# A change to a kernel

A Trainium2 kernel in raw Bass. Each change is traced through the code before it is run; then its result is given, and at the end why.

## The kernel

This version passes the check below. Parts that the changes do not touch are left out, as marked.

~~~python
from contextlib import ExitStack
import numpy as np
import concourse.bass as bass
from concourse import mybir
F32 = mybir.dt.float32
I32 = mybir.dt.int32
BF16 = mybir.dt.bfloat16
ACT = mybir.ActivationFunctionType
ALU = mybir.AluOpType
AX = mybir.AxisListType
P = 128
BATCH, SEQ, DIM = 16, 64, 128
TOKENS = BATCH * SEQ
TILES = TOKENS // P
HEADS, HEAD_DIM = 16, 8
HALF = 512
PK_HEADS, PK_KEYS, PK_TOP = 8, 32, 4
PK_EXPERTS = 128
PK_GROUPS = 2 * PK_HEADS
PK_FAR = PK_EXPERTS // PK_KEYS
AE, AE_HID = 8, 64
FE, FE_HID, FE_TOP = 16, 64, 4
PAIRS = FE // 2 + 1
L_HEADS, L_DIM = 2, 64
KEYS = 2 * SEQ
HIDDEN, RANK = 512, 16
CHUNKS = HIDDEN // P
EPS = 1e-5
MASKED = -1e30
SCALE8 = float(HEAD_DIM ** -0.5)
V_COLS = 32
RING_K, RING_Q, RING_V = 4, 8, 5
PAIRS_H = HEADS // 2
POOL_HEADS = 12
PACK = [
    ("ident", P), ("w1t", P), ("w2t", P), ("ones", P),
    ("rows", 5 * P),
    ("pk_wq", 2 * P), ("pk_bq", 2), ("pk_gamma", 1), ("pk_beta", 1), ("pk_keys", 2 * P),
    ("pk_group", 32), ("pk_mean", P), ("pk_down", P), ("pk_up", P),
    ("a1_q", P), ("a1_k", P), ("a1_v", P), ("a1_o", P), ("head_rows", HEADS),
    ("r_w1", AE_HID), ("r_g", 1), ("r_b", 1), ("r_w2", AE),
    ("e_qb", AE), ("e_kb", AE), ("e_vb", AE * AE), ("e_ob", P),
    ("e_q", AE * P), ("e_k", AE * P), ("e_v", AE * P), ("e_o", AE * P),
    ("a2_q", P), ("a2_qp", P), ("a2_k", P), ("a2_kp", P), ("a2_v", P), ("a2_o", P),
    ("cosq", SEQ), ("sinq", SEQ), ("cosk", SEQ), ("sink", SEQ),
    ("f_gate", FE), ("f_w1", PAIRS * P), ("f_w3", PAIRS * P), ("f_w2", PAIRS * P),
    ("x_g", 1), ("x_b", 1), ("l_g", 1), ("l_b", 1), ("q_gamma", 1), ("k_gamma", 1),
    ("l3_q", P), ("l3_kv", 2 * P), ("l3_o", P),
    ("b_fc", HIDDEN), ("b_proj", CHUNKS * P), ("b_v", P), ("b_ut", HIDDEN), ("b_fb", RANK), ("b_gate", 1),
]
OFFSET, _at = {}, 0
for _name, _width in PACK:
    OFFSET[_name] = (_at, _width)
    _at += _width
PACK_COLS = _at
GROUPS = ["rows", "pk_up", "head_rows", "e_ob", "e_o", "sink", "f_w2", "b_gate"]
def group_ends():
    return [OFFSET[name][0] + OFFSET[name][1] for name in GROUPS]
def build(nc, d_x, d_ctx, d_ctxt, d_pack, d_gates, d_qpos, d_kpos, d_mask, d_keep, d_out, layers=8):
    ctx = ExitStack()
    with ctx:
        def sb(name, cols, dt=F32):
            return ctx.enter_context(nc.sbuf_tensor(name, [P, cols], dt))
        def sem(name):
            return ctx.enter_context(nc.semaphore(name))
        bank = [ctx.enter_context(nc.psum_tensor(f"bank{i}", [P, HALF], F32)) for i in range(8)]
        pack = sb("pack", PACK_COLS)
        def W(name, a=0, n=None, rows=P):
            at, width = OFFSET[name]
            return pack[0:rows, at + a:at + a + (width if n is None else n)]
        X = sb("X", TOKENS)
        H = sb("H", TOKENS)
        HT = sb("HT", TOKENS)
        CT = sb("ctxT", TOKENS)
        KBD = sb("KBD", RING_K * 2 * HEADS * SEQ)
        SCR = sb("scratch", 16384)
        VM = sb("VM", RING_V * 2 * PAIRS_H * V_COLS)
        QT = sb("QT", RING_Q * P)
        KT = sb("KT", RING_Q * P)
        PB = sb("probs", 2 * HEADS * SEQ)
        PTB = sb("probsT", 2 * HEADS * SEQ)
        OTB = sb("heads_outT", 2 * P)
        gates_in = sb("gates_in", 8)
        gate = sb("gate", 8)
        stats = sb("stats", TILES * 6)
        mv = sb("mean_var", TILES * 2)
        var_eps = sb("var_eps", TILES)
        rstd = sb("rstd", TILES)
        neghalf = sb("neghalf", 2 * P)
        rowmax = sb("rowmax", HEADS)
        rsum = sb("rsum", 2 * HEADS)
        qpos = sb("qpos", TILES, I32)
        qposf = sb("qposf", TILES)
        kpos = PB[:, 0:TILES * SEQ].bitcast(I32)
        mask = PB[:, TILES * SEQ:2 * TILES * SEQ].bitcast(I32)
        keep = sb("keep", SEQ, I32)
        ND = QT[:, 0:TILES * SEQ]
        MADD = QT[:, TILES * SEQ:2 * TILES * SEQ]
        small = sb("small", 512)
        GATES = sb("expert_gates", TILES * AE)
        GT = H[0:AE, :]
        OB = sb("out_bias", P)
        Xt = X[:, :].rearrange("p (t d) -> p t d", t=TILES)
        Ht = H[:, :].rearrange("p (t d) -> p t d", t=TILES)
        Ct = QT[:, :].rearrange("p (t d) -> p t d", t=TILES)
        KBDu = KBD[:, :].rearrange("p (u b h k) -> p u b h k", u=RING_K, b=2, h=HEADS)
        VMu = VM[:, :].rearrange("p (u b j c) -> p u b j c", u=RING_V, b=2, j=PAIRS_H)
        MV = mv[:, :].rearrange("p (t c) -> p t c", c=2)
        STATS = stats[:, :].rearrange("p (t c) -> p t c", c=6)
        ident = W("ident")
        row_at = {"b0": 0, "b3": P, "rb1": 2 * P, "rb2": 3 * P}
        in_x = sem("in_x")
        in_ctx = sem("in_ctx")
        in_small = sem("in_small")
        in_pack = [sem(f"in_pack_{g}") for g in GROUPS]
        layer_end = sem("layer_end")
        own = {e: sem(f"own_{e}") for e in ("vector", "pool", "scalar")}
        zeroed = sem("zeroed")
        consts = sem("consts")
        gate_ready = sem("gate_ready")
        var_ready = sem("var_ready")
        rstd_ready = sem("rstd_ready")
        normed = sem("normed")
# ... lines 124 to 128 left out
        class Order:
            def __init__(self, eng, name):
                self.eng, self.sem, self.n = eng, own[name], 0
            def mark(self, ins):
                ins.then_inc(self.sem, 1)
                self.n += 1
            def settle(self):
                self.eng.wait_ge(self.sem, self.n)
            def link(self, ins):
                self.mark(ins)
                self.settle()
        def end_layer(eng, k):
            eng.drain().then_inc(layer_end, 1)
            eng.wait_ge(layer_end, 5 * (k + 1))
        first_use = {0: (0,), 1: (1,), 2: (2,), 3: (3, 4), 4: (5,), 5: (6,), 6: (7,)}
        def norm_vector(v, order, src, dst, n):
            for t in range(TILES):
                order.mark(v.bn_stats(STATS[:, t, :], src(t)))
            order.settle()
            for t in range(TILES):
                last = v.bn_aggr(MV[:, t, :], STATS[:, t, :])
            last.then_inc(var_ready, 1)
            v.wait_ge(rstd_ready, n + 1)
            for t in range(TILES):
                v.tensor_scalar(dst(t), src(t), MV[:, t, 0:1], rstd[:, t:t + 1], ALU.subtract, ALU.mult)\
                    .then_inc(normed, 1)
        def norm_pool(g, order, n):
            g.wait_ge(var_ready, n + 1)
            order.link(g.tensor_scalar(var_eps[:, :], MV[:, :, 1], EPS, None, ALU.add))
            g.tensor_tensor(rstd[:, :], var_eps[:, :], neghalf[:, 0:TILES], ALU.pow).then_inc(rstd_ready, 1)
        def turn_tensor(pe, src, norm_n, banks=(0, 1)):
            for t in range(TILES):
                pe.wait_ge(normed, TILES * norm_n + t + 1)
                ins = pe.transpose(bank[banks[t // 4]][:, P * (t % 4):P * (t % 4) + P], src(t), ident)
                if t % 4 == 3:
                    ins.then_inc(turned, 1)
        def turn_scalar(a, n, banks=(0, 1)):
            for j in range(2):
                a.wait_ge(turned, 2 * n + j + 1)
                a.copy(HT[:, HALF * j:HALF * j + HALF], bank[banks[j]][:, :]).then_inc(ht_ready, 1)
        def x_tile(t):
            return Xt[:, t, :]
        def h_tile(t):
            return Ht[:, t, :]
        def ht(t, n=1):
            return HT[:, P * t:P * (t + n)]
        def add_to_x(v, k, half, src):
            xs = X[:, HALF * half:HALF * half + HALF]
            return v.scalar_tensor_tensor(xs, src, gate[:, k:k + 1], xs, ALU.mult, ALU.add)
        CS = small[:, 0:BATCH]
        CSB = SCR[:, 0:TOKENS]
        def l0x_vector(v, o):
            v.wait_ge(in_ctx, 16)
            o.link(v.tensor_reduce(CS, CT[:, :].rearrange("p (b s) -> p b s", b=BATCH), AX.X, ALU.add))
            v.tensor_scalar(CSB.rearrange("p (b s) -> p b s", b=BATCH),
                            CS[:, :, None].to_broadcast([P, BATCH, SEQ]), 1.0 / SEQ, None, ALU.mult)\
                .then_inc(ctx_mean, 1)
            v.wait_ge(in_x, 16)
            norm_vector(v, o, x_tile, h_tile, 0)
            v.wait_ge(gate_ready, 1)
            for j in range(2):
                v.wait_ge(l0_out, j + 1)
                add_to_x(v, 0, j, bank[2 + j][:, :])
        def l0x_tensor(pe):
            pe.wait_ge(in_pack[0], 16)
            turn_tensor(pe, h_tile, 0)
            pe.wait_ge(ctx_mean, 1)
            for t in range(TILES):
                pe.wait_ge(ht_ready, t // 4 + 1)
                out = bank[2 + t // 4][:, P * (t % 4):P * (t % 4) + P]
                pe.matmul(out, ht(t), W("w1t"), start=True, stop=False)
                pe.matmul(out, CSB[:, P * t:P * t + P], W("w2t"), start=False, stop=False)
                ins = pe.matmul(out, W("ones", rows=1), W("rows", row_at["b0"], P, rows=1), start=False, stop=True)
                if t % 4 == 3:
                    ins.then_inc(l0_out, 1)
# ... lines 204 to 236 left out
        def l0f_keys_vector(v, o):
            v.tensor_tensor(keysq, W("pk_keys"), W("pk_keys"), ALU.mult).then_inc(pk_keysq, 1)
            v.wait_ge(pk_keysum, 1)
            v.tensor_scalar(knorm, bank[2][:, 0:2 * PK_KEYS], 1e-24, None, ALU.max).then_inc(pk_keyn2, 1)
        def l0f_spread_keys_vector(v):
            v.wait_ge(pk_keyr, 1)
            shape = [P, 4, 2 * PK_KEYS]
            v.tensor_tensor(keybd.rearrange("p (h k) -> p h k", h=4), W("pk_keys").rearrange("p (h k) -> p h k", h=4),
                            knorm[:, None, :].to_broadcast(shape), ALU.mult).then_inc(pk_keyready, 1)
        def l0f_vector(v, o):
            norm_vector(v, o, x_tile, h_tile, 1)
# ... lines 248 to 283 left out
            for step in range(TILES + 2):
# ... lines 285 to 297 left out
                if 0 <= t < TILES:
# ... lines 299 to 308 left out
                    v.tensor_tensor(p0nt[:, t], first[:, :, 0:PK_FAR],
                                    near[:, :, None].to_broadcast([P, PK_HEADS, PK_FAR]), ALU.mult).then_inc(pk_p0, 1)
                    o.mark(v.tensor_reduce(farw[:, t:t + 1], rem, AX.X, ALU.add))
                t = step - 2
# ... lines 313 to 404 left out
        def l0f_pool(g, o):
# ... lines 406 to 409 left out
            for step in range(TILES + 1):
# ... lines 411 to 415 left out
                if 0 <= t < TILES:
# ... lines 417 to 421 left out
                    g.tensor_tensor(pw[:, t % 2], p0nt[:, t][:, :, :, None].to_broadcast(shape),
                                    second[:, :, None, :].to_broadcast(shape), ALU.mult).then_inc(pk_pw, 1)
                    position_mask_pool(g, t)
        a_proj, a_q, a_k, a_v = sem("a_proj"), sem("a_q"), sem("a_k"), sem("a_v")
# ... lines 426 to 435 left out
        class Attention:
            def __init__(self, first, experts, tiles_before, gate_k, wq, wk, wv, wo, self_kv, rope=False, biased=False,
                         keys=None):
                self.first, self.experts, self.n = first, experts, experts * TILES
                self.tiles_before, self.gate_k = tiles_before, gate_k
                self.wq, self.wk, self.wv, self.wo = wq, wk, wv, wo
                self.self_kv, self.rope, self.biased, self.keys = self_kv, rope, biased, keys
# ... lines 443 to 447 left out
        S_BANK, PT_BANK, O_BANK, PJ_BANK, Y_BANK = (0, 1), (2, 3), 4, (5, 6), 7
        PROJECTED = cross1.n + moe.n
# ... lines 450 to 527 left out
        def attend_scalar(a, A, steps=None):
            for s in steps or range(A.n + lead_pv + 1):
                i = s - 1
                if 0 <= i < A.n:
# ... lines 532 to 534 left out
                    if not A.rope:
# ... lines 536 to 543 left out
                        else:
                            a.copy(KT[:, q0:q0 + P], pj[:, 0:P]).then_inc(a_k, 1)
                            a.mul(QT[:, q0:q0 + P], pj[:, P:2 * P], SCALE8).then_inc(a_q, 1)
                    if A.rope:
                        a.wait_ge(rope_k, 2)
# ... lines 549 to 566 left out
                if 0 <= i < A.n:
                    g = A.first + i
                    for half in range(2):
# ... lines 570 to 572 left out
                        at = 1024 * (g % 2) + HALF * half
                        a.copy(PTB[:, at:at + HALF], bank[PT_BANK[half]][:, :]).then_inc(a_pt[half], 1)
                i = s - lead_pv
                if 0 <= i < A.n:
                    g = A.first + i
                    a.wait_ge(a_pv, g + 1)
                    if g >= 2:
                        a.wait_ge(a_out, g - 1)
                    a.copy(OTB[:, P * (g % 2):P * (g % 2) + P], bank[O_BANK][:, 0:P]).then_inc(a_ots, 1)
                i = s - lead_s
                if 0 <= i < A.n:
# ... lines 584 to 668 left out
        def l1x_vector(v, o):
            norm_vector(v, o, x_tile, h_tile, 2)
            attend_vector(v, o, cross1)
        def l1x_pool(g, o):
            norm_pool(g, o, 2)
            attend_pool(g, cross1)
        bias_heads = bias1.rearrange("p t h k -> p h t k")
        def position_bias_scalar(a):
            for h in range(HEADS):
                ins = a.mul(bias_heads[:, h], ND.rearrange("p (t k) -> p t k", t=TILES),
                            float(np.float32((2.0 ** (-8.0 / HEADS)) ** (h + 1))))
            ins.then_inc(a_sloped, 1)
        def position_mask_pool(g, t):
            g.tensor_tensor(bias1[:, t], bias1[:, t],
                            MADD[:, SEQ * t:SEQ * t + SEQ][:, None, :].to_broadcast([P, HEADS, SEQ]), ALU.add)
# ... lines 684 to 692 left out
        def pick(v, o, logits, n, top, sub_sem, exp_sem, out, buf):
# ... lines 694 to 699 left out
            o.mark(v.tensor_tensor(mt, lt, m8t[:, :, top - 1:top].to_broadcast([P, TILES, n]), ALU.is_ge))
            v.tensor_tensor(et, lt, m8t[:, :, 0:1].to_broadcast([P, TILES, n]), ALU.subtract).then_inc(sub_sem, 1)
            v.wait_ge(exp_sem, 1)
            o.settle()
# ... lines 704 to 707 left out
        def l1f_vector(v, o):
            norm_vector(v, o, x_tile, h_tile, 3)
            v.tensor_scalar(qb_scaled[:, :], W("e_qb"), SCALE8, None, ALU.mult).then_inc(r_ob, 1)
            v.wait_ge(r_h, 1)
            norm_vector(v, o, lambda t: bank[2][:, AE_HID * t:AE_HID * (t + 1)],
                        lambda t: r1[:, AE_HID * t:AE_HID * (t + 1)], 4)
            v.wait_ge(r_logits, 1)
            gt = GATES[:, :].rearrange("p (t e) -> p t e", t=TILES)
            pick(v, o, bank[3][:, 0:TILES * AE].rearrange("p (t e) -> p t e", t=TILES), AE, 2, r_sub, r_exp, gt,
                 (lg, lge, msk, m8)).then_inc(r_gates, 1)
            v.wait_ge(r_gates, 1)
            attend_vector(v, o, moe)
# ... lines 720 to 753 left out
        def l1f_scalar(a):
            turn_scalar(a, 3)
            a.wait_ge(r_turned, 1)
            a.copy(OB[0:AE, :], bank[7][0:AE, 0:P]).then_inc(r_ready, 1)
            a.wait_ge(r_ob, 1)
            attend_scalar(a, moe, range(0, 2))
            for j in range(2):
                a.wait_ge(r_turned, j + 2)
                a.activation(r1t[:, HALF * j:HALF * j + HALF], bank[j][0:AE_HID, :], ACT.Relu,
                             bias=W("r_b", rows=AE_HID), scale=W("r_g", rows=AE_HID)).then_inc(r_relu, 1)
            a.wait_ge(r_sub, 1)
            a.activation(lge, lge, ACT.Exp).then_inc(r_exp, 1)
            for j in range(2):
                a.wait_ge(r_gt, j + 1)
                a.copy(GT[0:AE, HALF * j:HALF * j + HALF], bank[(4, 7)[j]][0:AE, :]).then_inc(r_ready, 1)
            attend_scalar(a, moe, range(2, moe.n + lead_pv + 1))
        rp, rp_a, rp_b = sem("rp"), sem("rp_a"), sem("rp_b")
# ... lines 771 to 785 left out
        def l2x_vector(v, o):
            norm_vector(v, o, x_tile, h_tile, 5)
            for r in range(4):
# ... lines 789 to 794 left out
                def by_batch(x):
                    return x.rearrange("p (b s) -> p b s", b=8)
# ... lines 797 to 799 left out
                v.tensor_tensor(by_batch(t_sin[:, at:at + HALF]), by_batch(bank[3 + 2 * (r % 2)][:, :]),
                                W(f"sin{src}")[:, None, :].to_broadcast(shape), ALU.mult).then_inc(rp_b, 1)
            attend_vector(v, o, cross2)
        def l2x_pool(g, o):
            norm_pool(g, o, 5)
            for r in range(4):
                g.wait_ge(rp_b, r + 1)
                at = HALF * (r % 2)
                dst, ready = (KT, rope_k) if r < 2 else (QT, rope_q)
                g.tensor_tensor(dst[:, at:at + HALF], t_cos[:, at:at + HALF], t_sin[:, at:at + HALF], ALU.add)\
                    .then_inc(ready, 1)
            attend_pool(g, cross2)
# ... lines 812 to 815 left out
        silu = SCR[:, 9216:10240]
        gated = SCR[:, 10240:11264]
        comb = SCR[:, 12288:13312].rearrange("p (t e) -> p t e", t=TILES)
        flg, fle, fmk, fm8 = SCR[:, 13312:13440], SCR[:, 13440:13568], SCR[:, 13568:13696], SCR[:, 13696:13760]
        flg3 = flg.rearrange("p (t e) -> p t e", t=TILES)
        f_part = SCR[:, 13760:13824].bitcast(BF16).rearrange("p (t e) -> p t e", t=TILES)
        comb_b = SCR[:, 11264:11776].bitcast(BF16)
        pick_three = PB[:, 0:HALF].bitcast(BF16)
        f_pick, f_w = sem("f_pick"), sem("f_w")
        pick_row = KT
        def l2f_vector(v, o):
            o.mark(v.memset(SCR[:, 12288:13312], 0.0))
            o.mark(v.tensor_copy(KT[:, :].rearrange("p (r c) -> p r c", c=SEQ),
                                 ident[:, 0:BATCH, None].to_broadcast([P, BATCH, SEQ])))
            o.settle()
            three = ident[:, 0:3 * 32].rearrange("p (k r) -> p r k", k=3)[:, 0:FE, :]
            o.link(v.tensor_reduce(flg[:, 0:FE], three, AX.X, ALU.add))
            v.tensor_copy(pick_three.rearrange("p (r c) -> p r c", c=SEQ),
                          flg[:, 0:FE, None].to_broadcast([P, FE, SEQ])).then_inc(f_pick, 1)
            norm_vector(v, o, x_tile, h_tile, 6)
            v.wait_ge(f_pick, 1)
            v.wait_ge(f_logits, 1)
            pick(v, o, bank[2][:, 0:TILES * FE].rearrange("p (t e) -> p t e", t=TILES), FE, FE_TOP, f_sub, f_exp,
                 flg3, (flg, fle, fmk, fm8)).then_inc(f_w, 1)
            v.wait_ge(f_w, 1)
            for k_ in range(2):
                o.link(v.tensor_copy(f_part, flg3))
                o.mark(v.tensor_copy(comb[:, :, 32 * k_:32 * k_ + FE], f_part))
                o.link(v.tensor_tensor(flg3, flg3, f_part, ALU.subtract))
            v.tensor_copy(comb[:, :, 64:64 + FE], flg3).then_inc(f_comb, 1)
            for r in range(2 * PAIRS):
                e, half = r // 2, r % 2
                at = HALF * (r % 2)
                dst = act_t[:, e, HALF * half:HALF * half + HALF]
                shared = e == PAIRS - 1
                v.wait_ge(f_silu, r + 1)
                g_ = dst if shared else gated[:, at:at + HALF]
                ins = v.tensor_tensor(g_, bank[2 + r % 2][:, :], silu[:, at:at + HALF], ALU.mult)
                ins.then_inc(f_gated, 1)
                if not shared:
                    v.wait_ge(f_gated, r + 1)
                    v.tensor_tensor(dst, bank[4 + r % 2][:, :], g_, ALU.mult).then_inc(f_act, 1)
            v.wait_ge(in_ctx, 32)
            norm_vector(v, o, lambda t: Ct[:, t, :], lambda t: h3[:, t, :], 7)
            for j in range(2):
                v.wait_ge(f_out, j + 1)
                add_to_x(v, 5, j, bank[6 + j][:, :])
# ... lines 863 to 900 left out
        def l2f_scalar(a):
# ... lines 902 to 904 left out
            for j in range(2):
                a.wait_ge(f_ct, j + 1)
                a.copy(comb_b[:, HALF * j:HALF * j + HALF], bank[6 + j][:, :]).then_inc(f_ctr, 1)
            for r in range(2 * PAIRS):
                at = HALF * (r % 2)
# ... lines 910 to 914 left out
                a.activation(silu[:, at:at + HALF], bank[r % 2][:, :], ACT.Silu).then_inc(f_silu, 1)
        cat_t = SCR[:, 0:2048].rearrange("p (b j) -> p b j", b=BATCH)
        qq = SCR[:, 2048:3072]
        kk = SCR[:, 3072:5120]
        vv = SCR[:, 5120:7200].rearrange("p (b h c) -> p b h c", b=BATCH, h=L_HEADS)
        kt3 = SCR[:, 7200:9248].rearrange("p (b j) -> p b j", b=BATCH)
        pp = SCR[:, 9248:11296]
        ptt = SCR[:, 11296:13344].rearrange("p (h t q) -> p h t q", h=L_HEADS, t=TILES)
        h2 = SCR[:, 13344:14368].rearrange("p (t d) -> p t d", t=TILES)
        h3 = SCR[:, 14368:15392].rearrange("p (t d) -> p t d", t=TILES)
        sq3 = KBD[:, 0:3072]
        ss = KBD[:, 3072:3120]
        ssc = KBD[:, 3120:3168]
        rr = KBD[:, 3168:3216]
        madd3 = KBD[:, 3216:3472]
        qt3 = KBD[:, 3584:4608]
        on3 = KBD[:, 4608:5632]
        ot3 = KBD[:, 5632:6656]
        max3 = KBD[:, 6656:6672]
        inv3 = KBD[:, 6672:6688]
        l_cat, l_q, l_kv, l_qq, l_kk, l_sq, l_rn = (sem("l_cat"), sem("l_q"), sem("l_kv"), sem("l_qq"), sem("l_kk"),
                                                     sem("l_sq"), sem("l_rn"))
        l_inv, l_kn = sem("l_inv"), sem("l_kn")
        l_qkn, l_turn, l_qkt, l_s, l_sub, l_exp = (sem("l_qkn"), sem("l_turn"), sem("l_qkt"), sem("l_s"), sem("l_sub"),
                                                   sem("l_exp"))
        l_pt, l_ptt, l_o, l_on, l_ot, l_ots, l_y, l_mask = (sem("l_pt"), sem("l_ptt"), sem("l_o"), sem("l_on"),
                                                            sem("l_ot"), sem("l_ots"), sem("l_y"), sem("l_mask"))
        def l3x_vector(v, o):
            norm_vector(v, o, x_tile, h_tile, 8)
            v.wait_ge(normed, 9 * TILES)
            norm_vector(v, o, h_tile, lambda t: h2[:, t, :], 9)
            m3 = madd3.rearrange("p (h j) -> p h j", h=L_HEADS)
            o.link(v.memset(madd3, 0.0))
            for h in range(L_HEADS):
                ins = v.tensor_scalar(m3[0:BATCH, h, 0:SEQ], keep[0:BATCH, :], 0.0, MASKED, ALU.is_equal, ALU.mult)
            ins.then_inc(l_mask, 1)
            o.mark(v.memset(vv[:, :, :, L_DIM:L_DIM + 1], 1.0))
            v.wait_ge(l_qq, 2)
            o.link(v.tensor_tensor(sq3[:, 0:1024], qq, qq, ALU.mult))
            o.mark(v.tensor_reduce(ss[:, 0:16], sq3[:, 0:1024].rearrange("p (g d) -> p g d", d=L_DIM), AX.X, ALU.add))
            for r in range(8):
                at = 2 * P * r
                v.wait_ge(l_kk, r + 1)
                sq = sq3[:, 1024 + at:1024 + at + 2 * P]
                o.link(v.tensor_tensor(sq, kk[:, at:at + 2 * P], kk[:, at:at + 2 * P], ALU.mult))
                o.mark(v.tensor_reduce(ss[:, 16 + 4 * r:20 + 4 * r], sq.rearrange("p (g d) -> p g d", d=L_DIM), AX.X,
                                       ALU.add))
            o.settle()
            v.tensor_scalar(ssc, ss, 1.0 / L_DIM, 1e-16, ALU.mult, ALU.max).then_inc(l_sq, 1)
            v.wait_ge(l_rn, 2)
            v.reciprocal(rr, rr).then_inc(l_inv, 1)
            v.wait_ge(l_inv, 1)
            for r in range(4):
                x = kk[:, HALF * r:HALF * r + HALF].rearrange("p (g d) -> p g d", d=L_DIM)
                v.tensor_tensor(x, x, rr[:, 16 + 8 * r:24 + 8 * r, None].to_broadcast([P, 8, L_DIM]), ALU.mult)\
                    .then_inc(l_kn, 1)
            p3 = pp.rearrange("p (h t j) -> p h t j", h=L_HEADS, t=TILES)
            for r in range(4):
                h, part = r % 2, r // 2
                v.wait_ge(l_s, part + 1)
                s3 = bank[r][:, :].rearrange("p (t j) -> p t j", t=4)
                m = max3[:, 4 * r:4 * r + 4]
                o.link(v.tensor_reduce(m, s3, AX.X, ALU.max))
                v.tensor_tensor(p3[:, h, 4 * part:4 * part + 4, :], s3, m[:, :, None].to_broadcast([P, 4, KEYS]),
                                ALU.subtract).then_inc(l_sub, 1)
            for t in range(TILES):
                v.wait_ge(l_o, t // 2 + 1)
                o3 = bank[t // 2][:, 130 * (t % 2):130 * (t % 2) + 130].rearrange("p (h c) -> p h c", h=L_HEADS)
                r_ = inv3[:, 2 * t:2 * t + 2]
                o.link(v.reciprocal(r_, o3[:, :, L_DIM]))
                v.tensor_tensor(on3[:, P * t:P * t + P].rearrange("p (h d) -> p h d", h=L_HEADS), o3[:, :, 0:L_DIM],
                                r_[:, :, None].to_broadcast([P, L_HEADS, L_DIM]), ALU.mult).then_inc(l_on, 1)
            for j in range(2):
                v.wait_ge(l_y, j + 1)
                add_to_x(v, 6, j, bank[6 + j][:, :])
        def l3x_pool(g, o):
            norm_pool(g, o, 8)
            norm_pool(g, o, 9)
            g.wait_ge(l_inv, 1)
            x = qq.rearrange("p (g d) -> p g d", d=L_DIM)
            g.tensor_tensor(x, x, rr[:, 0:16, None].to_broadcast([P, 16, L_DIM]), ALU.mult).then_inc(l_qkn, 1)
        def l3x_tensor(pe):
            for n, src in ((7, h3), (9, h2)):
                turn_tensor(pe, lambda t, s_=src: s_[:, t, :], n, banks=(0, 1) if n == 9 else (2, 3))
            pe.wait_ge(l_cat, 4)
            for t in range(TILES):
                for b in range(2):
                    ins = pe.matmul(bank[t // 4][SEQ * b:SEQ * b + SEQ, P * (t % 4):P * (t % 4) + P],
                                    cat_t[:, 2 * t + b, SEQ:KEYS], W("l3_q"), start=True, stop=True)
                if t % 4 == 3:
                    ins.then_inc(l_q, 1)
            for b in range(BATCH):
                r = b // 2
                if b % 2 == 0 and r >= 4:
# ... lines 1009 to 1013 left out
            for r in range(6):
                if r == 0:
                    pe.wait_ge(l_qkn, 1)
                if r >= 2:
                    pe.wait_ge(l_kn, r - 1)
                src = qq if r < 2 else kk
                for j in range(4):
                    at = P * (4 * (r if r < 2 else r - 2) + j)
                    ins = pe.transpose(bank[r][:, P * j:P * j + P], src[:, at:at + P], ident)
                ins.then_inc(l_turn, 1)
            pe.wait_ge(l_qkt, 6)
            pe.wait_ge(l_mask, 1)
            for part in range(2):
                for t in range(4 * part, 4 * part + 4):
                    for h in range(L_HEADS):
                        out = bank[2 * part + h][:, KEYS * (t % 4):KEYS * (t % 4) + KEYS]
                        pe.matmul(out, pick_row[0:BATCH, P * t:P * t + P], madd3[0:BATCH, KEYS * h:KEYS * h + KEYS],
                                  start=True, stop=False)
                        for b in range(2):
                            rows = slice(L_DIM * h, L_DIM * h + L_DIM)
                            ins = pe.matmul(out[SEQ * b:SEQ * b + SEQ, :],
                                            qt3[rows, P * t + SEQ * b:P * t + SEQ * b + SEQ],
                                            kt3[rows, 2 * t + b, :], start=False, stop=True)
                ins.then_inc(l_s, 1)
            for r in range(4):
                h, part = r % 2, r // 2
                pe.wait_ge(l_exp, r + 1)
                for j in range(4):
                    at = 1024 * h + HALF * part + P * j
                    ins = pe.transpose(bank[4 + r][:, P * j:P * j + P], pp[:, at:at + P], ident)
                ins.then_inc(l_pt, 1)
            pe.wait_ge(l_ptt, 4)
            for t in range(TILES):
                for h in range(L_HEADS):
                    for b in range(2):
                        at = 130 * (t % 2) + 65 * h
# ... lines 1050 to 1054 left out
            for t in range(TILES):
                pe.wait_ge(l_on, t + 1)
                ins = pe.transpose(bank[4 + t // 4][:, P * (t % 4):P * (t % 4) + P], on3[:, P * t:P * t + P], ident)
                if t % 4 == 3:
                    ins.then_inc(l_ot, 1)
# ... lines 1060 to 1066 left out
        def l3x_scalar(a):
            for n in (1, 0):
                for j in range(2):
                    a.wait_ge(turned, 2 * (7 - n) + j + 1)
                    g_, b_ = (W("l_g"), W("l_b")) if n == 0 else (W("x_g"), W("x_b"))
                    dst = cat_t[:, 8 * j:8 * j + 8, SEQ * (1 - n):SEQ * (2 - n)]
                    a.activation(dst, bank[2 * n + j][:, :].rearrange("p (b s) -> p b s", b=8), ACT.Identity,
                                 bias=b_, scale=g_).then_inc(l_cat, 1)
            for j in range(2):
                a.wait_ge(l_q, j + 1)
                a.copy(qq[:, HALF * j:HALF * j + HALF], bank[j][:, :]).then_inc(l_qq, 1)
            for r in range(8):
                a.wait_ge(l_kv, r + 1)
                src = bank[4 + r % 4][:, :].rearrange("p (b c) -> p b c", b=2)
                a.copy(vv[:, 2 * r:2 * r + 2, :, 0:L_DIM],
                       src[:, :, P:2 * P].rearrange("p b (h d) -> p b h d", h=L_HEADS))
                a.copy(kk[:, 2 * P * r:2 * P * r + 2 * P].rearrange("p (b c) -> p b c", b=2), src[:, :, 0:P])\
                    .then_inc(l_kk, 1)
            a.wait_ge(l_sq, 1)
            a.activation(rr[:, 0:16], ssc[:, 0:16], ACT.Sqrt, scale=float(L_DIM)).then_inc(l_rn, 1)
            a.activation(rr[:, 16:48], ssc[:, 16:48], ACT.Sqrt).then_inc(l_rn, 1)
            for r in range(6):
                a.wait_ge(l_turn, r + 1)
                dst = qt3[:, HALF * r:HALF * r + HALF] if r < 2 else \
                    SCR[:, 7200 + HALF * (r - 2):7200 + HALF * (r - 1)]
                a.mul(dst, bank[r][:, :], W("q_gamma") if r < 2 else W("k_gamma")).then_inc(l_qkt, 1)
            for r in range(4):
                h, part = r % 2, r // 2
                at = 1024 * h + HALF * part
                a.wait_ge(l_sub, r + 1)
                a.activation(pp[:, at:at + HALF], pp[:, at:at + HALF], ACT.Exp).then_inc(l_exp, 1)
            for r in range(4):
                h, part = r % 2, r // 2
                a.wait_ge(l_pt, r + 1)
                a.copy(ptt[:, h, 4 * part:4 * part + 4, :].rearrange("p t q -> p (t q)"), bank[4 + r][:, :])\
                    .then_inc(l_ptt, 1)
            for j in range(2):
                a.wait_ge(l_ot, j + 1)
                a.copy(ot3[:, HALF * j:HALF * j + HALF], bank[4 + j][:, :]).then_inc(l_ots, 1)
        b_abs, b_sum, b_scale, b_tern = sem("b_abs"), sem("b_sum"), sem("b_scale"), sem("b_tern")
        b_t1, b_t1s, b_m, b_w, b_h, b_relu, b_r2, b_y = (sem("b_t1"), sem("b_t1s"), sem("b_m"), sem("b_w"), sem("b_h"),
# ... lines 1108 to 1124 left out
            def ternary(w, total, n, scale, half, neg, out, shape=None):
                def s(x):
                    return x if shape is None else x[:, None, :].to_broadcast(shape)
                o.link(v.tensor_scalar(scale, total, 1.0 / n, 1e-5, ALU.mult, ALU.max))
                o.link(v.tensor_scalar(half, scale, -0.5, None, ALU.mult))
                o.link(v.tensor_tensor(neg, w, s(half), ALU.is_lt))
                o.link(v.tensor_scalar(half, scale, 0.5, None, ALU.mult))
                o.link(v.tensor_tensor(out, w, s(half), ALU.is_gt))
                o.link(v.tensor_tensor(out, out, neg, ALU.subtract))
                return v.tensor_tensor(out, out, s(scale), ALU.mult)
# ... lines 1135 to 1140 left out
            def by_chunk(x):
                return x.rearrange("p (c d) -> p c d", c=CHUNKS)
# ... lines 1143 to 1154 left out
        def l3f_tensor(pe):
# ... lines 1156 to 1163 left out
            pe.wait_ge(b_t1s, 1)
            pe.matmul(bank[3][:, :], W("b_v", rows=RANK), t1, start=True, stop=True).then_inc(b_m, 1)
            turn_tensor(pe, h_tile, 10)
            pe.wait_ge(b_w, 1)
# ... lines 1168 to 1183 left out
        def l3f_scalar(a):
            a.activation(wabs, W("b_fc"), ACT.Abs).then_inc(b_abs, 1)
            a.activation(pabs, W("b_proj"), ACT.Abs).then_inc(b_abs, 1)
            a.wait_ge(b_t1, 1)
            a.copy(t1, bank[3][0:RANK, :]).then_inc(b_t1s, 1)
            turn_scalar(a, 8)
            for r in range(2 * CHUNKS):
                at = HALF * (r % 2)
                a.wait_ge(b_h, r + 1)
                if r >= 2:
                    a.wait_ge(b_r2, r - 1)
                a.activation(rl[:, at:at + HALF], bank[(2, 3)[r % 2]][:, :], ACT.Relu).then_inc(b_relu, 1)
# ... lines 1196 to 1198 left out
        def _(sp):
            ends = [0] + group_ends()
            def load_pack(g):
                sp.dma_start(pack[:, ends[g]:ends[g + 1]], d_pack[:, ends[g]:ends[g + 1]]).then_inc(in_pack[g], 16)
            sp.dma_start(Xt, d_x.rearrange("(t p) d -> p t d", p=P)).then_inc(in_x, 16)
            load_pack(0)
            sp.dma_start(CT[:, :], d_ctxt).then_inc(in_ctx, 16)
            sp.dma_start(gates_in[:, :], d_gates).then_inc(in_small, 16)
            load_pack(1)
            sp.dma_start(qpos[:, :], d_qpos).then_inc(in_small, 16)
            sp.dma_start(kpos[:, :], d_kpos).then_inc(in_small, 16)
            sp.dma_start(mask[:, :], d_mask).then_inc(in_small, 16)
            sp.dma_start(keep[0:BATCH, :], d_keep).then_inc(in_small, 16)
            for g in range(2, len(GROUPS)):
                load_pack(g)
            for k in range(8):
                if k < layers:
                    if k == 5:
                        sp.dma_start(Ct, d_ctx.rearrange("(t p) d -> p t d", p=P)).then_inc(in_ctx, 16)
                for g in first_use.get(k + 1, ()):
                    sp.wait_ge(in_pack[g], 16)
                end_layer(sp, k)
            sp.dma_start(d_out.rearrange("(t p) d -> p t d", p=P), Xt).then_inc(out_stored, 16)
            sp.wait_ge(out_stored, 16)
        @block.gpsimd
        def _(g):
            o = Order(g, "pool")
            g.memset(neghalf[:, :], -0.5).then_inc(consts, 1)
            g.wait_ge(consts, 1)
            for k in range(8):
                if k < layers:
                    if k == 0:
                        norm_pool(g, o, 0)
                        g.memset(VM[:, :], 0.0).then_inc(zeroed, 1)
                    elif k == 1:
                        l0f_pool(g, o)
                    elif k == 2:
                        l1x_pool(g, o)
                    elif k == 3:
                        norm_pool(g, o, 3)
                        norm_pool(g, o, 4)
                        attend_pool(g, moe)
                    elif k == 4:
                        l2x_pool(g, o)
                    elif k == 5:
                        norm_pool(g, o, 6)
                        norm_pool(g, o, 7)
                    elif k == 6:
                        l3x_pool(g, o)
                    elif k == 7:
                        norm_pool(g, o, 10)
                end_layer(g, k)
        @block.scalar
        def _(a):
            a.wait_ge(in_small, 16 * 5)
            a.activation(gate[:, :], gates_in[:, :], ACT.Tanh).then_inc(gate_ready, 1)
            for k in range(8):
                if k < layers:
                    if k == 0:
                        turn_scalar(a, 0)
                    elif k == 1:
                        turn_scalar(a, 1)
                        l0f_scalar(a)
                    elif k == 2:
                        turn_scalar(a, 2)
                        attend_scalar(a, cross1)
                    elif k == 3:
                        l1f_scalar(a)
                    elif k == 4:
                        turn_scalar(a, 4)
                        attend_scalar(a, cross2)
                    elif k == 5:
                        l2f_scalar(a)
                    elif k == 6:
                        l3x_scalar(a)
                    elif k == 7:
                        l3f_scalar(a)
                end_layer(a, k)
        @block.tensor
        def _(pe):
            for k in range(8):
                if k < layers:
                    if k == 0:
                        l0x_tensor(pe)
                    elif k == 1:
                        turn_tensor(pe, h_tile, 1)
                        l0f_tensor(pe)
                    elif k == 2:
                        turn_tensor(pe, h_tile, 2)
                        attend_tensor(pe, cross1)
                    elif k == 3:
                        l1f_tensor(pe)
                    elif k == 4:
                        l2x_tensor(pe)
                    elif k == 5:
                        l2f_tensor(pe)
                    elif k == 6:
                        l3x_tensor(pe)
                    elif k == 7:
                        l3f_tensor(pe)
                end_layer(pe, k)
        @block.vector
        def _(v):
            o = Order(v, "vector")
            for k in range(8):
                if k < layers:
                    if k == 0:
                        l0x_vector(v, o)
                        v.wait_ge(in_small, 16 * 5)
                        o.link(v.tensor_copy(qposf[:, :], qpos[:, :]))
                        for t in range(TILES):
                            o.mark(v.tensor_scalar(ND[:, SEQ * t:SEQ * t + SEQ], kpos[:, SEQ * t:SEQ * t + SEQ],
                                                   qposf[:, t:t + 1], None, ALU.subtract))
                        o.mark(v.tensor_scalar(MADD[:, :], mask, 0.0, MASKED, ALU.is_equal, ALU.mult))
                    elif k == 1:
                        l0f_vector(v, o)
                    elif k == 2:
                        l1x_vector(v, o)
                    elif k == 3:
                        l1f_vector(v, o)
                    elif k == 4:
                        l2x_vector(v, o)
                    elif k == 5:
                        l2f_vector(v, o)
                    elif k == 6:
                        l3x_vector(v, o)
                    elif k == 7:
                        l3f_vector(v, o)
                end_layer(v, k)
def lay_out(i):
    f = {k: np.asarray(v) for k, v in i.items()}
    blocks = {}
    def put(name, a, rows=P):
        a = np.asarray(a, np.float32) if a.dtype == np.float32 else a
        full = np.zeros((P, OFFSET[name][1]), np.float32)
        full[0:a.shape[0], 0:a.shape[1]] = a
        blocks[name] = full
    def col(a):
        return a.reshape(-1, 1)
# ... lines 1338 to 1341 left out
    rows = np.zeros((1, 5 * P), np.float32)
# ... lines 1343 to 1359 left out
    same = np.equal.outer(np.arange(P) % 32, np.arange(P) % 32)
# ... lines 1361 to 1385 left out
    put("a2_o", f["L2_xattn_Wo"].T)
    freq = 1.0 / 10000.0 ** (np.arange(0, HEAD_DIM, 2, dtype=np.float32) / np.float32(HEAD_DIM))
    angle = np.outer(np.arange(SEQ, dtype=np.float32), freq.astype(np.float32)).astype(np.float32)
    cos = np.tile(np.cos(angle).T, (2 * HEADS, 1))
    sin = np.sin(angle).T
    sin = np.tile(np.concatenate([-sin, sin]), (HEADS, 1))
    put("cosq", (cos * SCALE8).astype(np.float32))
    put("sinq", (sin * SCALE8).astype(np.float32))
    put("cosk", cos.astype(np.float32))
    put("sink", sin.astype(np.float32))
    put("f_gate", f["L2_ffn_gate_w"].T)
    for n, k in (("f_w1", "w1"), ("f_w3", "w3")):
        full = np.zeros((P, 2 * PAIRS, FE_HID), np.float32)
        full[:, 0:FE] = f["L2_ffn_" + k].transpose(2, 0, 1)
        full[:, FE] = f["L2_ffn_s" + k].T
        put(n, full.reshape(P, PAIRS * P))
    full = np.zeros((2, FE_HID, PAIRS, P), np.float32)
    full[:, :, 0:FE // 2] = f["L2_ffn_w2"].transpose(0, 2, 1).reshape(FE // 2, 2, FE_HID, P).transpose(1, 2, 0, 3)
    full[0, :, FE // 2] = f["L2_ffn_sw2"].T
    put("f_w2", full.reshape(P, PAIRS * P))
    for n, k in (("x_g", "ln_x_g"), ("x_b", "ln_x_b"), ("l_g", "ln_l_g"), ("l_b", "ln_l_b")):
        put(n, col(f["L3_xattn_" + k]))
    for n in ("q_gamma", "k_gamma"):
        put(n, col(np.concatenate([f["L3_xattn_" + n]] * L_HEADS)))
    put("l3_q", f["L3_xattn_W_q"])
    put("l3_kv", f["L3_xattn_W_kv"])
    put("l3_o", f["L3_xattn_W_out"])
    put("b_fc", f["L3_ffn_w_fc"].T)
    put("b_proj", f["L3_ffn_w_proj"].T.reshape(CHUNKS, P, P).transpose(1, 0, 2).reshape(P, CHUNKS * P))
    put("b_v", f["L3_ffn_v"])
    put("b_ut", f["L3_ffn_u"].T)
    put("b_fb", f["L3_ffn_fast_b"])
    put("b_gate", np.repeat(f["L3_ffn_gate"].reshape(1, 1), P, axis=0))
    context = f["ctx_1024"].reshape(TOKENS, DIM)
    gates = np.stack([f["g_xattn"], f["g_ffn"]], axis=1).reshape(1, 8)
    kpos = np.repeat(f["itok_BxS2_1_8191"][:, None, :], SEQ, axis=1)
    def by_tile(a):
        return np.ascontiguousarray(a.reshape(TILES, P, -1).transpose(1, 0, 2).reshape(P, -1))
    return {
        "x": np.ascontiguousarray(f["x"].reshape(TOKENS, DIM)),
        "ctx": np.ascontiguousarray(context),
        "ctxt": np.ascontiguousarray(context.T),
        "pack": np.concatenate([blocks[n] for n, _ in PACK], axis=1),
        "gates": np.ascontiguousarray(np.repeat(gates, P, axis=0)),
        "qpos": by_tile(f["itok_BxS_8_8191"].astype(np.int32)),
        "kpos": by_tile(kpos.astype(np.int32)),
        "mask": by_tile(f["mask_BxSxS2_if1"].astype(np.int32)),
        "keep": np.ascontiguousarray(f["mask_BxS2_bk0"].astype(np.int32)),
    }
def kernel(**inputs):
    import concourse.bacc as _bacc
    from concourse.bass_utils import run_bass_kernel_spmd as _run
    nc = _bacc.Bacc("TRN2", target_bir_lowering=False, num_devices=1)
    arrays = {f"in_{name}": a for name, a in lay_out(inputs).items()}
    args = [nc.dram_tensor(name, a.shape, mybir.dt.from_np(a.dtype), kind="ExternalInput").ap()
            for name, a in arrays.items()]
    out = nc.dram_tensor("out", (TOKENS, DIM), F32, kind="ExternalOutput").ap()
    build(nc, *args, out)
    r = _run(nc, [arrays], core_ids=[0])
    return r.results[0]["out"].reshape(BATCH, SEQ, DIM)
~~~

## The check

Each version is built for the chip and then run in the instruction-level simulator with its race detector on. The run must end, and the outputs must be finite and agree with the reference within bounds. A version can fail by a data race, a semaphore race, a deadlock, NaN or inf, wrong values, a read of memory that it has not written, or a refusal by the build. The simulator fills memory that was never written with NaN and refuses most reads of bytes that still belong to an earlier tile. The race detector takes semaphore waits and drains, with what follows from them, as order. Queue order serves between TensorE's matmuls and transposes, except in the row-tile case below; on another engine it does not order a compute instruction's write after an earlier compute instruction's read, whatever the distance. It also counts as data races, when nothing orders them, two engines on one PSUM bank and 32-partition quadrant, reads included; two matmuls from different row tiles of one tiling mode into one bank and quadrant; and two Pool instructions in which different Q7 cores both read or both write the same 16 partitions, the cores being counted from each operand's start partition. A wait on an engine's compute instruction covers its earlier compute instructions. Most reads of SBUF or PSUM bytes last written under another tensor's name are refused, padding included.

## Change 1, to the kernel above

~~~diff
--- before.py
+++ after.py
@@ -4,6 +4,7 @@
 from concourse import mybir
 F32 = mybir.dt.float32
 I32 = mybir.dt.int32
+U8 = mybir.dt.uint8
 BF16 = mybir.dt.bfloat16
 ACT = mybir.ActivationFunctionType
 ALU = mybir.AluOpType
@@ -44,7 +45,7 @@
     ("a2_q", P), ("a2_qp", P), ("a2_k", P), ("a2_kp", P), ("a2_v", P), ("a2_o", P),
     ("cosq", SEQ), ("sinq", SEQ), ("cosk", SEQ), ("sink", SEQ),
     ("f_gate", FE), ("f_w1", PAIRS * P), ("f_w3", PAIRS * P), ("f_w2", PAIRS * P),
-    ("x_g", 1), ("x_b", 1), ("l_g", 1), ("l_b", 1), ("q_gamma", 1), ("k_gamma", 1),
+    ("x_g", 1), ("x_b", 1), ("l_g", 1), ("l_b", 1), ("q_gamma", 1), ("k_gamma", 1), ("own_rows", P),
     ("l3_q", P), ("l3_kv", 2 * P), ("l3_o", P),
     ("b_fc", HIDDEN), ("b_proj", CHUNKS * P), ("b_v", P), ("b_ut", HIDDEN), ("b_fb", RANK), ("b_gate", 1),
 ]
@@ -93,7 +94,6 @@
         qposf = sb("qposf", TILES)
         kpos = PB[:, 0:TILES * SEQ].bitcast(I32)
         mask = PB[:, TILES * SEQ:2 * TILES * SEQ].bitcast(I32)
-        keep = sb("keep", SEQ, I32)
         ND = QT[:, 0:TILES * SEQ]
         MADD = QT[:, TILES * SEQ:2 * TILES * SEQ]
         small = sb("small", 512)
@@ -111,7 +111,7 @@
         row_at = {"b0": 0, "b3": P, "rb1": 2 * P, "rb2": 3 * P}
         in_x = sem("in_x")
         in_ctx = sem("in_ctx")
-        in_small = sem("in_small")
+        in_small, in_keep = sem("in_small"), sem("in_keep")
         in_pack = [sem(f"in_pack_{g}") for g in GROUPS]
         layer_end = sem("layer_end")
         own = {e: sem(f"own_{e}") for e in ("vector", "pool", "scalar")}
@@ -822,11 +822,8 @@
         comb_b = SCR[:, 11264:11776].bitcast(BF16)
         pick_three = PB[:, 0:HALF].bitcast(BF16)
         f_pick, f_w = sem("f_pick"), sem("f_w")
-        pick_row = KT
         def l2f_vector(v, o):
             o.mark(v.memset(SCR[:, 12288:13312], 0.0))
-            o.mark(v.tensor_copy(KT[:, :].rearrange("p (r c) -> p r c", c=SEQ),
-                                 ident[:, 0:BATCH, None].to_broadcast([P, BATCH, SEQ])))
             o.settle()
             three = ident[:, 0:3 * 32].rearrange("p (k r) -> p r k", k=3)[:, 0:FE, :]
             o.link(v.tensor_reduce(flg[:, 0:FE], three, AX.X, ALU.add))
@@ -926,15 +923,17 @@
         ss = KBD[:, 3072:3120]
         ssc = KBD[:, 3120:3168]
         rr = KBD[:, 3168:3216]
-        madd3 = KBD[:, 3216:3472]
-        qt3 = KBD[:, 3584:4608]
+        keep = KT[0:2, 0:P].bitcast(U8)
+        own_rows = KT[0:2, P:P + P // 2].bitcast(BF16)
+        mask3 = KT[0:2, HALF:2 * HALF].bitcast(BF16).rearrange("p (t j) -> p t j", t=TILES)
+        qt3 = (KBD[:, 3584:4608], KBD[:, 7168:8192])
         on3 = KBD[:, 4608:5632]
         ot3 = KBD[:, 5632:6656]
         max3 = KBD[:, 6656:6672]
         inv3 = KBD[:, 6672:6688]
         l_cat, l_q, l_kv, l_qq, l_kk, l_sq, l_rn = (sem("l_cat"), sem("l_q"), sem("l_kv"), sem("l_qq"), sem("l_kk"),
                                                      sem("l_sq"), sem("l_rn"))
-        l_inv, l_kn = sem("l_inv"), sem("l_kn")
+        l_inv, l_kn, l_zero = sem("l_inv"), sem("l_kn"), sem("l_zero")
         l_qkn, l_turn, l_qkt, l_s, l_sub, l_exp = (sem("l_qkn"), sem("l_turn"), sem("l_qkt"), sem("l_s"), sem("l_sub"),
                                                    sem("l_exp"))
         l_pt, l_ptt, l_o, l_on, l_ot, l_ots, l_y, l_mask = (sem("l_pt"), sem("l_ptt"), sem("l_o"), sem("l_on"),
@@ -943,11 +942,11 @@
             norm_vector(v, o, x_tile, h_tile, 8)
             v.wait_ge(normed, 9 * TILES)
             norm_vector(v, o, h_tile, lambda t: h2[:, t, :], 9)
-            m3 = madd3.rearrange("p (h j) -> p h j", h=L_HEADS)
-            o.link(v.memset(madd3, 0.0))
-            for h in range(L_HEADS):
-                ins = v.tensor_scalar(m3[0:BATCH, h, 0:SEQ], keep[0:BATCH, :], 0.0, MASKED, ALU.is_equal, ALU.mult)
-            ins.then_inc(l_mask, 1)
+            o.link(v.memset(mask3, 0.0))
+            v.tensor_copy(own_rows, W("own_rows", rows=2)).then_inc(l_mask, 1)
+            v.wait_ge(in_keep, 16)
+            v.tensor_scalar(mask3[:, :, 0:SEQ], keep.rearrange("p (t k) -> p t k", t=TILES), 0.0, MASKED,
+                            ALU.is_equal, ALU.mult).then_inc(l_mask, 1)
             o.mark(v.memset(vv[:, :, :, L_DIM:L_DIM + 1], 1.0))
             v.wait_ge(l_qq, 2)
             o.link(v.tensor_tensor(sq3[:, 0:1024], qq, qq, ALU.mult))
@@ -988,6 +987,8 @@
                 v.wait_ge(l_y, j + 1)
                 add_to_x(v, 6, j, bank[6 + j][:, :])
         def l3x_pool(g, o):
+            g.memset(qt3[0][L_DIM:P, :], 0.0).then_inc(l_zero, 1)
+            g.memset(qt3[1][0:L_DIM, :], 0.0).then_inc(l_zero, 1)
             norm_pool(g, o, 8)
             norm_pool(g, o, 9)
             g.wait_ge(l_inv, 1)
@@ -1022,18 +1023,18 @@
                     ins = pe.transpose(bank[r][:, P * j:P * j + P], src[:, at:at + P], ident)
                 ins.then_inc(l_turn, 1)
             pe.wait_ge(l_qkt, 6)
-            pe.wait_ge(l_mask, 1)
+            pe.wait_ge(l_mask, 2)
+            pe.wait_ge(l_zero, 2)
             for part in range(2):
-                for t in range(4 * part, 4 * part + 4):
-                    for h in range(L_HEADS):
-                        out = bank[2 * part + h][:, KEYS * (t % 4):KEYS * (t % 4) + KEYS]
-                        pe.matmul(out, pick_row[0:BATCH, P * t:P * t + P], madd3[0:BATCH, KEYS * h:KEYS * h + KEYS],
-                                  start=True, stop=False)
+                for h in range(L_HEADS):
+                    out = bank[2 * part + h]
+                    pe.matmul(out[:, :], own_rows, mask3[:, 4 * part:4 * part + 4, :].rearrange("p t j -> p (t j)"),
+                              start=True, stop=False)
+                    for t in range(4 * part, 4 * part + 4):
                         for b in range(2):
-                            rows = slice(L_DIM * h, L_DIM * h + L_DIM)
-                            ins = pe.matmul(out[SEQ * b:SEQ * b + SEQ, :],
-                                            qt3[rows, P * t + SEQ * b:P * t + SEQ * b + SEQ],
-                                            kt3[rows, 2 * t + b, :], start=False, stop=True)
+                            ins = pe.matmul(out[SEQ * b:SEQ * b + SEQ, KEYS * (t % 4):KEYS * (t % 4) + KEYS],
+                                            qt3[h][:, P * t + SEQ * b:P * t + SEQ * b + SEQ],
+                                            kt3[:, 2 * t + b, :], start=False, stop=(t % 4 == 3))
                 ins.then_inc(l_s, 1)
             for r in range(4):
                 h, part = r % 2, r // 2
@@ -1087,9 +1088,15 @@
             a.activation(rr[:, 16:48], ssc[:, 16:48], ACT.Sqrt).then_inc(l_rn, 1)
             for r in range(6):
                 a.wait_ge(l_turn, r + 1)
-                dst = qt3[:, HALF * r:HALF * r + HALF] if r < 2 else \
-                    SCR[:, 7200 + HALF * (r - 2):7200 + HALF * (r - 1)]
-                a.mul(dst, bank[r][:, :], W("q_gamma") if r < 2 else W("k_gamma")).then_inc(l_qkt, 1)
+                if r < 2:
+                    for h in range(L_HEADS):
+                        rows = slice(L_DIM * h, L_DIM * h + L_DIM)
+                        ins = a.mul(qt3[h][rows, HALF * r:HALF * r + HALF], bank[r][rows, :],
+                                    W("q_gamma")[rows])
+                    ins.then_inc(l_qkt, 1)
+                else:
+                    a.mul(SCR[:, 7200 + HALF * (r - 2):7200 + HALF * (r - 1)], bank[r][:, :], W("k_gamma"))\
+                        .then_inc(l_qkt, 1)
             for r in range(4):
                 h, part = r % 2, r // 2
                 at = 1024 * h + HALF * part
@@ -1208,12 +1215,12 @@
             sp.dma_start(qpos[:, :], d_qpos).then_inc(in_small, 16)
             sp.dma_start(kpos[:, :], d_kpos).then_inc(in_small, 16)
             sp.dma_start(mask[:, :], d_mask).then_inc(in_small, 16)
-            sp.dma_start(keep[0:BATCH, :], d_keep).then_inc(in_small, 16)
             for g in range(2, len(GROUPS)):
                 load_pack(g)
             for k in range(8):
                 if k < layers:
                     if k == 5:
+                        sp.dma_start(keep, d_keep).then_inc(in_keep, 16)
                         sp.dma_start(Ct, d_ctx.rearrange("(t p) d -> p t d", p=P)).then_inc(in_ctx, 16)
                 for g in first_use.get(k + 1, ()):
                     sp.wait_ge(in_pack[g], 16)
@@ -1250,7 +1257,7 @@
                 end_layer(g, k)
         @block.scalar
         def _(a):
-            a.wait_ge(in_small, 16 * 5)
+            a.wait_ge(in_small, 16 * 4)
             a.activation(gate[:, :], gates_in[:, :], ACT.Tanh).then_inc(gate_ready, 1)
             for k in range(8):
                 if k < layers:
@@ -1304,7 +1311,7 @@
                 if k < layers:
                     if k == 0:
                         l0x_vector(v, o)
-                        v.wait_ge(in_small, 16 * 5)
+                        v.wait_ge(in_small, 16 * 4)
                         o.link(v.tensor_copy(qposf[:, :], qpos[:, :]))
                         for t in range(TILES):
                             o.mark(v.tensor_scalar(ND[:, SEQ * t:SEQ * t + SEQ], kpos[:, SEQ * t:SEQ * t + SEQ],
@@ -1407,6 +1414,7 @@
         put(n, col(f["L3_xattn_" + k]))
     for n in ("q_gamma", "k_gamma"):
         put(n, col(np.concatenate([f["L3_xattn_" + n]] * L_HEADS)))
+    put("own_rows", np.equal.outer(np.arange(2), np.arange(P) // SEQ).astype(np.float32))
     put("l3_q", f["L3_xattn_W_q"])
     put("l3_kv", f["L3_xattn_W_kv"])
     put("l3_o", f["L3_xattn_W_out"])
@@ -1430,7 +1438,8 @@
         "qpos": by_tile(f["itok_BxS_8_8191"].astype(np.int32)),
         "kpos": by_tile(kpos.astype(np.int32)),
         "mask": by_tile(f["mask_BxSxS2_if1"].astype(np.int32)),
-        "keep": np.ascontiguousarray(f["mask_BxS2_bk0"].astype(np.int32)),
+        "keep": np.ascontiguousarray(f["mask_BxS2_bk0"]).view(np.uint8).reshape(TILES, 2, SEQ).transpose(1, 0, 2)
+        .reshape(2, TILES * SEQ).copy(),
     }
 def kernel(**inputs):
     import concourse.bacc as _bacc
~~~

### Trace

1. The diff, hunk by hunk.
- `U8` added.
- PACK gains `own_rows`, 128 columns, in the last group (`b_gate`).
- The `keep` tensor is removed; semaphores `in_keep` and `l_zero` are added.
- `pick_row` and its `tensor_copy` into KT leave `l2f_vector`.
- `keep`, `own_rows` and `mask3` become views of KT on partitions 0:2; `qt3` becomes two KBD ranges.
- `l3x_vector` builds `mask3` and `own_rows`; `l_mask` counts to 2.
- `l3x_pool` zeroes half of each `qt3[h]`.
- The score matmuls in banks 0 to 3 are regrouped: one mask matmul per bank, then eight with K = 128.
- `l3x_scalar` writes `qt3` per head.
- The `keep` DMA moves to k == 5; `in_small` waits become `16 * 4`.
- `lay_out` puts `own_rows` and views the mask as uint8.

2. `in_small`. The DMAs left are `gates_in`, `qpos`, `kpos`, `mask`: four, total 64. Both waits ask 64, the full count.

3. `own_rows` in the pack. It lies in group 7; `first_use` maps 6 to `(7,)`, so SP waits `in_pack[7]` at k = 5 before `end_layer(sp, 5)`. The copy in layer 6 follows that barrier. SBUF gains 512 bytes in `pack` and loses 256 with `keep`; the sum is skipped.

4. KT ranges, in fp32 columns: `keep` 0:128 (512 bytes), `own_rows` 128:192 (128 bf16), `mask3` 512:1024 (1024 bf16, [2, 8, 128]). They are disjoint and inside KT's 1024 columns. Is the `keep` DMA ordered after KT's last use? SP issues it at k == 5, after `end_layer(sp, 4)` saw `layer_end` at 25, each engine's increment riding a drain. The printed layer 5 code no longer touches KT; parts of `l2f_tensor` and `l2f_scalar` are left out. The reader has `v.wait_ge(in_keep, 16)`, one DMA on its own semaphore. All three views keep the name KT.

5. Host shape of `keep`. `.view(np.uint8).reshape(TILES, 2, SEQ)` needs 1024 bytes, so a one-byte mask of [16, 64]. The reference's dtype is not printed; a wider type would raise an error in the reshape. The view is written for a boolean array. Then `keep[b, 64t + k]` is the mask of batch 2t + b; the destination is [2, 512] U8 and the source uint8, so no cast falls on SP's queue.

6. The removed copy took one `o.mark` and no wait. `Order.n` is counted in Python, so `o.settle()` now waits for the memset alone.

7. VectorE in layer 6. `o.link(v.memset(mask3, 0.0))` settles before the `tensor_scalar` rewrites columns 0:64 of each tile. The `own_rows` copy between them writes other bytes. Both increment `l_mask` from one engine, and the PE waits for 2, the total. The U8 input is converted to float; `is_equal 0` times -1e30 fits the bf16 range. The following `vv` memset touches SCR only.

8. Pool memsets. `qt3[0][64:128]` covers KBD 3584:4608, `qt3[1][0:64]` covers KBD 7168:8192; KBD has 4·2·16·64 = 8192 columns, so the range ends exactly at the edge, above `inv3` (6688). Does the Q7 rule bite? It concerns different cores on the same 16 partitions. Counting from each start partition, the first memset puts cores 0 to 3 on partitions 64 to 127, the second puts cores 0 to 3 on 0 to 63: no shared partition between these two.

9. The next neighbour on Pool is `norm_pool(g, o, 8)`: `g.tensor_scalar(var_eps[:, :], MV[:, :, 1], ...)`, all 128 partitions from 0. It writes partitions 64 to 79 with core 4. The first memset writes partitions 64 to 79 with core 0, since its operand starts at 64. Likewise 80 to 95: core 5 against core 1. So different cores both write the same 16 partitions. The check's rule names partitions, not bytes, so `var_eps` and KBD being different tensors does not remove the pair.

10. Is anything ordering the first memset before that `tensor_scalar`? Between them stands only `g.wait_ge(var_ready, 9)`. `var_ready` comes from VectorE's `bn_aggr` in `norm_vector(..., 8)`, which waits on nothing from the memsets. The memsets increment `l_zero`, and the only wait on it is `pe.wait_ge(l_zero, 2)` on TensorE, late in the layer. Pool never waits on `l_zero`, and the memsets are not marked through `o`; `order.link` comes after the `tensor_scalar`. The Trainium skill, GPSIMD Engine Reference, states that consecutive Pool instructions are no barrier between Q7 cores: a core starts its share of the next instruction once its own share is done. Queue order therefore gives nothing. The second memset starts at 0, so its cores match those of `var_eps`, and that pair is clean. The pair of the first memset and the `var_eps` write is unordered on every schedule.

11. ScalarE. For r = 0, h = 0 it writes `qt3[0][0:64, 0:512]` from `bank[0][0:64]`; h = 1 writes `qt3[1][64:128, 0:512]`. r = 1 fills 512:1024. These partitions complement the memsets, so every byte of both halves is written. The increment on the h = 1 instruction covers h = 0; `l_qkt` still reaches 6.

12. Score matmuls. part 0, h 0: `bank[0][:, :]` gets `own_rows`ᵀ·`mask3[:, 0:4]`, K = 2, 512 columns, `start=True`; row p takes mask row p // 64. The Trainium skill, PSUM — Partial Sum Buffer, states that such a matmul clears the bank's bits on the quadrants written and sets them on its columns, here all 512. t = 0, b = 0 adds into partitions 0:64, columns 0:128, with `kt3[:, 0, :]`; t = 3, b = 1 into 64:128, 384:512, batch 7. The last, part 1, h 1, t = 7, b = 1, uses bank 3 and batch 15. The zero half of `qt3[h]` cancels the other head, and `kt3` is written in full. All operands start at partition 0; the K = 2 matmul uses another tiling mode than the K = 128 ones, outside the row-tile rule. The `stop=False` ending for t % 4 < 3 has no effect on the chip by the same page. Banks 0 to 3 were read by ScalarE before `l_qkt` reached 6.

13. Weighing. The counts, layouts and values of steps 2 to 8, 11 and 12 close. The mask dtype in step 5 is unprinted and is a possible host error only. The fault of steps 9 and 10 is certain on every schedule: the memset of `qt3[0][L_DIM:P, :]` and the `var_eps` write place different Q7 cores on partitions 64 to 127 with no wait between them. It is met at the start of layer 6. The forecast is a data race.

Verdict before the run: it fails with a data race (chance of passing: 30 in 100).

### Result

The version failed with a data race.

~~~text
RaceCondition: Serialization hazard (Pool instruction with Q7 core 0 writing SBUF partitions 64-79 then Pool instruction with Q7 core 4 writing SBUF partitions 64-79): the earlier instruction is Pool instruction #213 and engine Pool is only synchronized with Pool instructions through #212 when the current instruction issues; two Q7 cores both reading, or both writing, the same 16 SBUF partitions at the same time can corrupt data and hang the Pool engine (seen on trn2 hardware). Make the Pool engine wait for the earlier instruction's completion before it issues the current one.
Earlier instruction:
I-595 :  PL Memset wait:S[layer_end]>=30 out=[dt.float32@KBD_set+527872:[[8192, 64], [1, 1024]]] mode=Const constant=0  update:S[l_zero]++1
Current instruction:
I-598 :  PL TensorScalarPtr wait:S[var_ready]>=9 out=[dt.float32@var_eps_set:[[8, 128], [1, 8]]] in=[dt.float32@mean_var_set+1:[[16, 128], [2, 8]], 0.00001] op0=AluOpType.add reverse0=False op1=AluOpType.bypass reverse1=False apply_transpose=False is_tensor_scalar_addr=False is_scalar_tensor_tensor=False is_tensor_tensor_scan=False negate_second_output=False  update:S[own_pool]++1
~~~

## Trying a fix

Steps 9 and 10 found this fault. Earlier I-595, Pool #213, zeroes KBD from partition 64, so core 0 writes 64-79. Current I-598 writes `var_eps` there with core 4. Its `var_ready` >= 9 covers Pool only through #212. Pool must wait for its own `l_zero` increments.

~~~diff
--- before.py
+++ after.py
@@ -990,4 +990,5 @@
             g.memset(qt3[0][L_DIM:P, :], 0.0).then_inc(l_zero, 1)
             g.memset(qt3[1][0:L_DIM, :], 0.0).then_inc(l_zero, 1)
+            g.wait_ge(l_zero, 2)
             norm_pool(g, o, 8)
             norm_pool(g, o, 9)
~~~

The two memsets supply exactly 2 increments, so the wait ends and finishes both before `norm_pool(g, o, 8)`. No other engine's progress is needed, so no deadlock arises. TensorE's wait for 2 stays valid, and `own_pool` counts do not change. The other printed Pool work of layer 6 starts at partition 0. The remaining risk is a fault hidden behind the first stop, in the regrouped score matmuls, the KT views or left-out lines; the traced ranges and counts make that unlikely. Chance of passing: 90 in 100.

The patched version passed the check.

The run confirms that ordering both memsets before `norm_pool(g, o, 8)` lets the whole version pass; the patched version was not run on a chip. The patch cures the fault with a real completion wait and keeps the change whole. It gives up the overlap of both memsets with the `var_eps` write. The second memset already matched that write's cores, so a wait for 1 between the memsets should also do; no run tested it.

## Why change 1 failed

The deciding rule comes from the check and the message: two Q7 cores must not write the same 16 partitions unordered, whatever the bytes. In the passing kernel the `var_eps` `tensor_scalar` was Pool's first instruction after the `end_layer` drain and barrier, so no earlier Pool write could still be running. The message reports corruption and hangs on trn2 hardware.

The trace in hindsight. Steps 9 and 10 decided it, before the run, with the reported pair of cores and partitions.

Step 10, "Between them stands only `g.wait_ge(var_ready, 9)`", is false: the memset of `qt3[1][0:L_DIM, :]` also stands between; the quoted line is the only wait. The conclusion is unchanged. Step 12, "All operands start at partition 0", is false for the outputs: those with b = 1 start at partition 64, as the same step says. Only the stationary and moving operands all start at 0. Step 13, "with no wait between them", is too broad as worded: the wait on `var_ready` stands there, but it does not cover the memset.

Step 5 left the mask's dtype open; the run reaching layer 6 settles the reshape. Step 4 rested on left-out parts of `l2f_tensor` and `l2f_scalar`, step 12 on an assumed tiling mode; the patched version keeps those lines and passed, which clears them for the checker only. Step 8's finding that the memsets do not conflict fits both runs: the patched version still has no wait between them.

To carry over. When a change adds a Pool instruction, count the Q7 cores of each operand from its start partition. Compare them with the Pool instructions that may still run beside it, even those on other tensors. Where different cores both read or both write the same 16 partitions, the later instruction must come after the earlier one's completion. Pool's own wait on that completion, a drain, or a Pool wait from which it follows gives that order; a wait on another engine alone does not.
